# A change to a kernel

A Trainium2 kernel in raw Bass. Each change is traced through the code before it is run; then its result is given, and at the end why.

## The inputs

From the reference program:

~~~python
kernel_name = 'mk_gps_d1_gnn_r8_ed7cc2'
~~~

The reference program's inputs, by name, type and shape:

~~~text
x: float32 [6250, 256]
src: int32 [106250]
dst: int32 [106250]
L0_gnn_init_w1: float32 [2, 256, 128]
L0_gnn_w1: float32 [2, 128, 128]
L0_gnn_root_w1: float32 [2, 256, 128]
L0_gnn_b1: float32 [2, 128]
L0_gnn_init_w2: float32 [2, 128, 64]
L0_gnn_w2: float32 [2, 64, 64]
L0_gnn_root_w2: float32 [2, 128, 64]
L0_gnn_b2: float32 [2, 64]
L0_gnn_fc1_w: float32 [64, 128]
L0_gnn_fc1_b: float32 [128]
L0_gnn_fc2_w: float32 [128, 256]
L0_gnn_fc2_b: float32 [256]
L0_mix_wq: float32 [256, 256]
L0_mix_wk: float32 [256, 256]
L0_mix_wv: float32 [256, 256]
L0_mix_wo: float32 [256, 256]
L0_mix_bo: float32 [256]
L0_mix_ln_k_g: float32 [64]
L0_mix_ln_k_b: float32 [64]
L0_mix_ln_v_g: float32 [64]
L0_mix_ln_v_b: float32 [64]
L0_ffn_router_w1: float32 [256, 128]
L0_ffn_router_b1: float32 [128]
L0_ffn_router_w2: float32 [128, 6]
L0_ffn_router_b2: float32 [6]
L0_ffn_expert_w1: float32 [6, 256, 256]
L0_ffn_expert_b1: float32 [6, 256]
L0_ffn_expert_w2: float32 [6, 256, 256]
L0_ffn_expert_b2: float32 [6, 256]
L0_ffn_expert_w3: float32 [6, 256, 256]
L0_ffn_expert_b3: float32 [6, 256]
~~~

## The kernel

This version passes the check below. Parts that the changes do not touch are left out, as marked.

~~~python
from contextlib import ExitStack
import numpy as np
import concourse.bass as bass
from concourse import mybir
ALU = mybir.AluOpType
ACT = mybir.ActivationFunctionType
X = mybir.AxisListType.X
F32 = mybir.dt.float32
F16 = mybir.dt.float16
I32 = mybir.dt.int32
DVE = mybir.EngineType.DVE
PE = mybir.EngineType.PE
ACTE = mybir.EngineType.Activation
P = 128
# ... lines 15 to 17 left out
TILES = -(-N // P)
NP = TILES * P
LAST = N - (TILES - 1) * P
WIN = 448
WINS = NP // WIN
G = 8
COLS = G * TILES
# ... lines 25 to 32 left out
ROW = SUB * P
# ... lines 34 to 38 left out
STARTS = RUNS * HALF // STEP
BATCHES = TILES // SUB
PAIRS = WINS // 2
PG = GROUPS // PAIRS
NOWHERE = 8191
PIECES = 7
PT = TILES // PIECES
EPS = 1e-5
EXPERTS = 6
# ... lines 48 to 50 left out
REGION = -(-NP // SLOT) * SLOT
ROWW = D + 6
PACK = 7 * D + 4
# ... lines 54 to 57 left out
class Steps:
    def __init__(self, eng, sem, base=0):
        self.eng, self.sem, self.base, self.n = eng, sem, base, 0
    def done(self, ins):
        ins.then_inc(self.sem, 1)
        self.n += 1
    def settle(self):
        self.eng.wait_ge(self.sem, self.base + self.n)
# ... lines 66 to 68 left out
class Carve:
    def __init__(self, whole):
        self.whole, self.at = whole, 0
    def take(self, *shape, dt=F32):
        n = int(np.prod(shape))
        flat = self.whole[:, self.at:self.at + n]
# ... lines 75 to 83 left out
def gps_layer(nc, a, out):
    def dram(name, shape, dt):
        return nc.dram_tensor(name, shape, dt, kind="Internal").ap()
    fresh_d = dram("fresh_d", (P, TILES, 2, D), F16)
    adj_d = dram("adj_d", (WINS, P, TILES * WIN), F16)
    lin_d = dram("lin_d", (P * ROW,), I32)
    runs_d = dram("runs_d", (STARTS, P), I32)
    bounds_d = dram("bounds_d", (PAIRS, PG), I32)
    deg_d = dram("deg_d", (TILES, P), F32)
    dinv_d = dram("dinv_d", (TILES, P), F32)
    xnT_d = dram("xnT_d", (P, 2 * NP), F32)
    root1_d = dram("root1_d", (P, 2 * NP), F32)
    row_d = dram("row_d", (2 * (EXPERTS - 1) * REGION, ROWW), F32)
    part_d = dram("part_d", ((EXPERTS - 1) * REGION, ROWW), F32)
    pack_d = dram("pack_d", (EXPERTS, P, PACK), F32)
    with ExitStack() as whole:
        def sem(name):
            return whole.enter_context(nc.semaphore(name))
        def keep(name, shape, dt):
            return whole.enter_context(nc.sbuf_tensor(name, shape, dt))
        ident = keep("ident", [P, P], F32)
        dinv = keep("dinv", [P, TILES], F32)
# ... lines 106 to 116 stand in the diff
    E1 = 65
    x_all = words(other).rearrange("p (j f) -> p j f", f=D)
    scratch = Carve(words(split))
    key_x = scratch.take(RUNS)
    lane_of_x = scratch.take(RUNS)
    in_pair = scratch.take(PG)
    bounds = scratch.take(GROUPS * 2, dt=I32)
    w_root = scratch.take(2, 2, P)
    sums = scratch.take(4, E1)[0:E1]
    left = scratch.take(4, 64)[0:E1]
# ... lines 127 to 130 left out
    scratch.at = 4 * SUB * D
    dinv_w = scratch.take(WIN)
    rin = scratch.take(2, WIN)
    w_one = scratch.take(2, P)
    assert scratch.at <= 5 * SUB * D
    scratch.at = late = 5 * SUB * D
# ... lines 137 to 142 left out
    scratch.at = late
    hid = scratch.take(2, 2 * WIN)
    fresh = scratch.take(SUB * D).bitcast(F16).rearrange("p (u s c) -> p u s c", u=SUB, s=2)
    with ExitStack() as main:
        def sb(name, shape, dt=F32):
            return main.enter_context(nc.sbuf_tensor(name, shape, dt))
        iota_col = sb("iota_col", [P, COLS], F16)
        iota_two = sb("iota_two", [P, P, 2], F16)
        rel = sb("rel", [P, PAIRS, 2, PG])
        lane_two = sb("lane_two", [P, GROUPS, 2], F16)
# ... lines 153 to 158 left out
        def flag(engine):
            _, got = nc.values_load_multi_w_load_instructions(
                any_x[0:1, 0:1], engines=[engine], min_val=0, max_val=RUNS,
                skip_runtime_bounds_check_because="a count of at most half the runs")
            return got[0]
        with ExitStack() as mid:
            def tmp(name, shape, dt=F32):
                return mid.enter_context(nc.sbuf_tensor(name, shape, dt))
            def bank(name, shape):
                return mid.enter_context(nc.psum_tensor(name, shape, F32))
# ... lines 169 to 284 left out
            with nc.Block() as block:
                @block.sync
                def _(sp):
# ... lines 288 to 298 left out
                    sp.dma_start(lin_d.rearrange("(p x) -> p x", p=P), code_i).then_inc(e_lin, 16)
                    sp.wait_ge(e_lin, 16)
                    sp.dma_start(runs_d[:, :], bass.AP(lin_d.tensor, 0, [[STEP, STARTS], [1, P]])).then_inc(e_runs, 16)
# ... lines 302 to 312 left out
                    sp.dma_start(xin.rearrange("p (b r) -> p b r", r=P), bass.AP(lin_d.tensor, 0, [[HALF, P], [HALF * P, XB], [1, P]])).then_inc(x_in, 16)
                    sp.wait_ge(e_idx, 3)
                    sp.dma_start(bounds_d.rearrange("q p -> p q"), bound_i[:, :], allow_slow_non_contiguous=True).then_inc(e_bndd, 16)
                    for i in range(BATCHES):
                        if i == 3:
                            sp.wait_ge(e_deg, 1)
                            sp.dma_start(deg_d.rearrange("j n -> (j n)").rearrange("(q p d) -> p q d", p=PG, d=G), deg[:, :, :]).then_inc(e_degd, 16)
                            sp.wait_ge(e_bndd, 16)
                            sp.dma_start(first_i, bounds_d.rearrange("(o q) p -> o (q p)", o=1)).then_inc(e_bndb, 16)
                            sp.wait_ge(e_degd, 16)
                            sp.dma_start(by_tile[:, 0, :], deg_d[:, :]).then_inc(t_in, 16)
                        if i == BATCHES - 1:
                            sp.wait_ge(t_dn, 1)
                            sp.dma_start(dinv_d[:, :], by_tile[:, 1, :]).then_inc(t_dd, 16)
# ... lines 327 to 332 left out
                        for q, tiles in enumerate(quads):
                            if tiles[-1] // SUB == i:
                                n = len(tiles) * P
                                sp.wait_ge(f_re, 2 * (q + 1))
                                sp.dma_start(root1_d.rearrange("p (k n) -> p k n", k=2)[:, :, tiles[0] * P:tiles[0] * P + n], rt[:, q % 2, :, 0:n]).then_inc(f_rs[q % 2], 16)
# ... lines 338 to 344 left out
                def _(pool):
                    nc.gpsimd.iota(eights[:, :], [[G, GROUPS]], base=0, channel_multiplier=0, allow_small_or_imprecise_dtypes=True).then_inc(e_pool, 1)
                    nc.gpsimd.memset(ident[:, :], 0.0).then_inc(e_pool, 1)
# ... lines 348 to 366 left out
                def _(dve):
# ... lines 368 to 429 left out
                    def column(k):
                        e.then(nc.vector.tensor_scalar(hit[:, :, :], near_rel[:, :, :], k - 0.5, None, ALU.is_lt))
                        e.then(nc.vector.tensor_reduce(cum[:, :, k], hit[:, :, :], X, ALU.add))
# ... lines 433 to 439 left out
                    def flags():
                        nc.vector.tensor_tensor(deg[:, :, :], cum[:, :, 1:CUMS], cum[:, :, 0:G], ALU.subtract).then_inc(e_deg, 1)
# ... lines 442 to 488 left out
                    def long_way():
# ... lines 490 to 509 left out
                        with dve.Fori(0, ROW) as x:
                            dve.wait_ge(h_used, x + 1)
                            nc.vector.tensor_scalar(hot_lane[:, :], iota_col[:, 0:P], dst_f[:, bass.ds(x, 1)], None, ALU.is_equal)
                            nc.vector.tensor_scalar(hot_tile[:, :], iota_col[:, 0:TILES], tile_f[:, bass.ds(x, 1)], None, ALU.is_equal).then_inc(h_ready, 1)
# ... lines 514 to 553 left out
                    def low(j):
                        dve.wait_ge(f_hi, j + 1)
                        nc.vector.scalar_tensor_tensor(other[:, j, 1, :], row_bank(j)[:, 0:D], dinv[:, j:j + 1], other[:, j, 0, :], ALU.mult, ALU.subtract).then_inc(f_lo, 1)
# ... lines 557 to 644 left out
                def _(pe):
                    mm = nc.tensor.matmul
# ... lines 647 to 679 left out
                    def long_way():
# ... lines 681 to 690 left out
                        with pe.Fori(0, ROW) as x:
                            pe.wait_ge(h_ready, x + 1)
                            mm(h_ps[0][:, 0:TILES], hot_lane[:, :], hot_tile[:, :], start=False, stop=False, skip_group_check=True).then_inc(h_used, 1)
                        mm(h_ps[0][:, 0:TILES], none16[:, 0:P], none16[:, 0:TILES], start=False, stop=True, skip_group_check=True).then_inc(t_deg, 1)
                    def degrees():
# ... lines 696 to 699 left out
                        with pe.Else():
                            pe.wait_ge(t_in, 16)
                            nc.tensor.transpose(h_ps[0][:, 0:TILES], by_tile[:, 0, :], ident[0:TILES, 0:TILES]).then_inc(t_deg, 1)
# ... lines 703 to 747 left out
                    for j in range(STEPS):
# ... lines 749 to 756 left out
                        if j == DEG_AT + 3:
                            pe.wait_ge(t_v, DINV)
                            nc.tensor.transpose(h_ps[1][0:TILES, 0:P], dinv[:, :], ident[:, :]).then_inc(t_back, 1)
# ... lines 760 to 769 left out
                def _(act):
# ... lines 771 to 807 left out
                    def high(j):
                        act.wait_ge(f_h, j + 1)
                        act.wait_ge(f_xs, 32 * batch_done(j))
                        nc.scalar.activation(other[:, j, 0, :], row_bank(j)[:, 0:D], ACT.Copy, scale=dinv[:, j:j + 1]).then_inc(f_hi, 1)
# ... lines 812 to 830 left out
                        i, f = divmod(j - SUB, SUB)
                        if f == 0 and 0 <= i < BATCHES:
                            act.wait_ge(f_b, i + 1)
                            nc.scalar.activation(root[:, :, :], inv[:, :, :], ACT.Sqrt).then_inc(f_sq, 1)
                        if j >= LAG:
                            high(j - LAG)
            nc.clear_and_free_semaphores(early)
            nc.all_engine_barrier()
        def bank(name, shape):
            return main.enter_context(nc.psum_tensor(name, shape, F32))
# ... lines 841 to 847 stand in the diff
        lane_x = sb("lane_x", [P, P], F16)
        group_ps = [bank(f"group_ps{i}", [P, COLS]) for i in range(BANKS)]
        acc = [[bank(f"first_sum{b}{k}", [P, 512]) for k in range(2)] for b in range(2)]
        pj = [bank(f"pj0{k}", [P, 512]) for k in range(2)]
        TAKEN = (range(0, 3), range(3, SUB))
        HALVES = 2 * TILES
# ... lines 854 to 861 stand in the diff
        def turn_bounds(engine, turn_no):
            _, got = nc.values_load_multi_w_load_instructions(
                bounds[0:1, bass.ds(turn_no * (GPI * 2), GPI * 2)], engines=[engine], min_val=0, max_val=RUNS,
                skip_runtime_bounds_check_because="counts of at most all runs")
            return got
        def in_acc(k):
            return acc[0][k][0:64, :].rearrange("p (h d) -> p h d", h=2)
        with nc.Block() as block:
            @block.sync
            def _(sp):
                for s in b_stored + [z_rows]:
# ... lines 873 to 877 left out
                    sp.dma_start(ln_lr[64:E1, k, :], a[f"L0_mix_ln_{kind}_b"].rearrange("(o e) -> o e", o=1)).then_inc(t_w, 16)
                sp.dma_start(w_one[:, :, :], a["L0_gnn_w1"].rearrange("k f g -> f k g")).then_inc(t_w, 16)
                def rows_out(p):
                    sp.wait_ge(z_lo, (p + 1) * SUB + 2)
                    sp.dma_start(fresh_d[:, p * SUB:(p + 1) * SUB, :, :], fresh[:, :, :, :]).then_inc(z_rows, 16)
                for w in range(WINS):
                    b = w % 2
                    sp.wait_ge(z_hid, w + 1)
                    sp.dma_start(rin[:, :, :], root1_d.rearrange("p (k n) -> p k n", k=2)[:, :, w * WIN:(w + 1) * WIN]).then_inc(z_in, 16)
                    sp.dma_start(dinv_w[:, :], dinv_d.rearrange("h (o p) -> o (h p)", o=1)[:, w * WIN:(w + 1) * WIN].broadcast_to([P, WIN])).then_inc(z_in, 16)
# ... lines 888 to 902 stand in the diff
                act.sem_inc(b_free, BANKS)
                def turned_out(w, at):
                    g = w * PER + at
# ... lines 906 to 912 stand in the diff
                    act.wait_ge(z_pr, j + 1)
                    if u == 0:
                        act.wait_ge(z_rows, pair * 16 + 16)
                    nc.scalar.activation(fresh[:, u, 0, :], pj[u % 2][:, 0:D], ACT.Copy, scale=dinv[:, j:j + 1]).then_inc(z_hi, 1)
                def quick():
                    hooks = {13 + 6 * n: n for n in range(4)}
                    for w in range(WINS):
                        for at in range(PER):
                            turned_out(w, at)
# ... lines 922 to 937 left out
            def _(dve):
# ... lines 939 to 942 left out
                def group(pair, gp, u):
                    g = pair * PG + gp
                    dve.wait_ge(b_used, g + 1)
                    nc.vector.tensor_tensor(lanes[:, u % 4, :, :], iota_two[:, :, :],
                                            lane_two[:, bass.ds(g, 1), :].broadcast_to([P, P, 2]), ALU.is_equal)
                    for s in range(2):
                        nc.vector.tensor_scalar(place[:, 2 * u % RING + s, :], iota_col[:, 0:Q4],
                                                rel[:, :, :, :].rearrange("p q s g -> p (q s g)")[:, bass.ds(pair * (2 * PG) + gp + s * PG, 1)],
                                                None, ALU.is_equal).then_inc(b_ready, 1)
                def finished(pair, b):
                    w = pair * 2 + b
                    dve.wait_ge(z_sums, w + 1)
                    dve.wait_ge(z_in, pair * 64 + (b * 32 + 32))
                    v = Steps(dve, z_v, w * 4)
                    for k in range(2):
                        one = hid[:, k, b * WIN:(b + 1) * WIN]
                        v.then(nc.vector.tensor_tensor(one, acc[b][k][:, 0:WIN], dinv_w[:, :], ALU.mult))
                        v.then(nc.vector.tensor_tensor(one, one, rin[:, k, :], ALU.add))
                        m = nc.vector.tensor_scalar(one, one, 0.0, None, ALU.max)
                    m.then_inc(z_hid, 1)
                def rows(pair, u):
                    j = pair * SUB + u
                    hi, lo, ps = fresh[:, u, 0, :], fresh[:, u, 1, :], pj[u % 2][:, 0:D]
                    dve.wait_ge(z_hi, j + 1)
                    nc.vector.scalar_tensor_tensor(lo, ps, dinv[:, bass.ds(j, 1)], hi, ALU.mult, ALU.subtract).then_inc(z_lo, 1)
                def scales():
                    dve.wait_ge(t_w, 16 * 7)
                    for k in range(2):
                        nc.vector.tensor_scalar(ln_lr[0:64, k, :], ident[0:64, 0:64], ln_g[:, k:k + 1], None, ALU.mult).then_inc(t_ln, 1)
# ... lines 972 to 1009 left out
                def slow(pair):
                    with dve.Fori(0, 2 * TURNS) as t:
                        got = turn_bounds(DVE, pair * (2 * TURNS) + t)
                        for u in range(GPI):
                            gp = t * GPI + u
                            first, count = got[2 * u], got[2 * u + 1]
                            group(pair, gp, u)
                            with dve.If(count > 0):
                                with dve.Fori(0, count) as c:
                                    at = nc.s_assert_within(dve.snap(first + c * 2), 0, RUNS - 1)
                                    x = dve.snap(extras)
                                    dve.wait_ge(b_xused, x)
                                    nc.vector.tensor_scalar(x_key[:, :], key_x[:, bass.ds(at, 1)], of_pair[:, bass.ds(pair, 1)], None,
                                                            ALU.subtract).then_inc(b_xk, 1)
                                    dve.wait_ge(b_xk, x)
                                    nc.vector.tensor_scalar(place_x[:, :], iota_col[:, :], in_pair[:, bass.ds(gp, 1)], x_key[:, :],
                                                            ALU.add, ALU.is_equal)
                                    nc.vector.tensor_scalar(lane_x[:, :], iota_col[:, 0:P], lane_of_x[:, bass.ds(at, 1)], None,
# ... lines 1028 to 1035 left out
                with dve.If(more_edges > 0):
# ... lines 1037 to 1040 left out
                    with dve.Fori(0, PAIRS) as pair:
# ... lines 1042 to 1045 left out
            def _(pe):
                mm = nc.tensor.matmul
                more_edges = flag(PE)
                for s, n in ((b_used, RING // 2), (b_xused, 1), (z_hid, 1), (z_lo, 2)):
# ... lines 1050 to 1052 left out
                def opened(g, u):
                    pe.wait_ge(b_free, g + 1)
                    pe.wait_ge(b_ready, g * 2 + 1)
                    mm(group_ps[u % BANKS][:, 0:Q4], lanes[:, u % 4, :, 0], place[:, 2 * u % RING, :], start=True, stop=True, skip_group_check=True)
                def closed(g, u):
                    pe.wait_ge(b_ready, g * 2 + 2)
                    return mm(group_ps[u % BANKS][:, Q4:COLS], lanes[:, u % 4, :, 1], place[:, 2 * u % RING + 1, :], start=True, stop=True,
                              skip_group_check=True)
                def passed(pair, b, lo, hi):
                    w = pair * 2 + b
                    for n in range(lo, hi):
                        h, rest = divmod(n, 4)
                        if n == 0:
# ... lines 1066 to 1072 stand in the diff
                def projected(pair, b, u):
                    j = pair * SUB + u
                    if u == TAKEN[b][0]:
                        pe.wait_ge(z_hid, pair * 2 + (b + 2))
                        pe.wait_ge(t_w, 16 * 7)
                    pe.wait_ge(z_lo, j + 1)
                    for k in range(2):
                        m = mm(pj[u % 2][:, k * P:(k + 1) * P], hid[:, k, u * P:(u + 1) * P], w_one[:, k, :], start=True, stop=True)
                    m.then_inc(z_pr, 1)
                def wo_turned():
                    pe.wait_ge(t_w, 16 * 7)
                    for h in range(4):
                        for c in range(2):
                            m = nc.tensor.transpose(in_acc(h // 2)[:, h % 2, c * P:(c + 1) * P], w_o[:, c, h * 64:(h + 1) * 64], ident[:, :])
                    m.then_inc(m_pe, 1)
                def lefts():
                    pe.wait_ge(t_ln, 2)
                    for h in range(4):
                        m = mm(pj[0][0:E1, h * 64:(h + 1) * 64], sums[:, h, :], ln_lr[:, 0, :], start=True, stop=True)
                    m.then_inc(m_pe, 1)
                def boths():
                    pe.wait_ge(m_dve, LEFT_IN)
                    for h in range(4):
                        m = mm(pj[1][0:64, h * 64:(h + 1) * 64], left[:, h, :], ln_lr[:, 1, :], start=True, stop=True)
                    m.then_inc(m_pe, 1)
                def asked():
                    pe.wait_ge(m_dve, BOTH_IN)
                    for h in range(4):
                        m = mm(in_acc(h // 2)[:, h % 2, :], both[:, h, :], w_q[:, h, :], start=True, stop=True)
                    m.then_inc(m_pe, 1)
                def mixed():
                    pe.wait_ge(m_dve, QUERIES_IN)
                    for c in range(2):
                        for h in range(4):
                            m = mm(pj[c][:, 0:D], queries[:, h, c * P:(c + 1) * P], w_oT[:, h, :], start=(h == 0), stop=(h == 3))
                    m.then_inc(m_pe, 1)
                mixing = {3: wo_turned, 7: lefts, 15: boths, 24: asked, 35: mixed}
                def quick():
                    hooks = {10 + 6 * n: n for n in range(4)}
                    span = LAST_AT - FIRST
                    def quota(at, half):
                        x = max(0, min(2 * span, 2 * (at - FIRST) + half))
                        return x * 4 * TILES // (2 * span)
                    for w in range(WINS):
# ... lines 1117 to 1134 left out
                def slow(pair):
                    with pe.Fori(0, 2 * TURNS) as t:
                        got = turn_bounds(PE, pair * (2 * TURNS) + t)
                        for u in range(GPI):
# ... lines 1139 to 1142 left out
                            with pe.If(count > 0):
                                with pe.Fori(0, count) as c:
                                    x = pe.snap(extras)
                                    pe.wait_ge(b_xready, x)
                                    mm(group_ps[u % BANKS][:, :], lane_x[:, :], place_x[:, :], start=False, stop=False,
# ... lines 1148 to 1151 left out
                            mm(group_ps[u % BANKS][:, Q4:COLS], lanes[:, u % 4, :, 1], place[:, 2 * u % RING + 1, :], start=False, stop=True,
                               skip_group_check=True).then_inc(b_used, 1)
                    for b in range(2):
                        passed(pair, b, 0, 4 * TILES)
                        for u in TAKEN[b]:
                            projected(pair, b, u)
                with pe.If(more_edges > 0):
                    for at in sorted(mixing):
                        mixing[at]()
                    with pe.Fori(0, PAIRS) as pair:
# ... lines 1162 to 1168 stand in the diff
    BLOCKS = (2, 2, 1, 1, 1)
    LAST_PASS = len(BLOCKS) - 1
    TAKEN = (range(0, 3), range(3, SUB))
# ... lines 1172 to 1177 stand in the diff
        w_two = sb("w_two", [P, P])
        w_rtwo = sb("w_rtwo", [P, P])
        b_two = sb("b_two", [P, 1])
# ... lines 1181 to 1187 stand in the diff
        PJ = 3
        pj = [ph.enter_context(nc.psum_tensor(f"pj{i}", [P, 512], F32)) for i in range(PJ)]
        r2 = ph.enter_context(nc.psum_tensor("r2", [P, 512], F32))
        root_two = words(split)[:, NP:2 * NP]
        latent = words(other)[:, NP:2 * NP]
# ... lines 1193 to 1199 stand in the diff
        c_last = sem("c_last_rows_in")
        p_v, p_hid, q_pr, q_hi, q_lo, r_pr, r_cp = (
            sem(n) for n in ("p_steps", "p_hidden", "q_projected", "q_high", "q_low", "r2_projected", "r2_copied"))
        def half(t, buf):
            if BLOCKS[t] == 2:
                return SIDES[buf][:, :, :, :]
            return SIDES[buf][:, :, :, :].rearrange("p j s c -> p (j s c)")[:, 0:TILES * D].rearrange("p (j s c) -> p j s c", j=TILES, s=2)
# ... lines 1207 to 1227 stand in the diff
                act.wait_ge(c_z, 1)
                for k in range(2):
                    q = slice(H * k, H * k + H)
                    act.dma_start(w_two0[:, q], a["L0_gnn_init_w2"][k]).then_inc(c_in, 16)
                    act.dma_start(w_rtwo[:, q], a["L0_gnn_root_w2"][k]).then_inc(c_in, 16)
                    act.dma_start(w_two[q, q], a["L0_gnn_w2"][k]).then_inc(c_in, 16)
                    act.dma_start(b_two[q, :], a["L0_gnn_b2"][k].rearrange("(g o) -> g o", o=1)).then_inc(c_in, 16)
                act.wait_ge(c_z, 2)
                chunk = [P, FOLD, BLANK]
                for w in range(CHUNKS):
                    act.wait_ge(p_hid, w // 2 + 1)
                    for to, n in ((row_d, w), (part_d, w // 2)):
                        if to is row_d or w % 2 == 0:
# ... lines 1241 to 1243 left out
                with act.Fori(0, PAIRS) as pair:
                    for b in range(2):
                        act.wait_ge(r_pr, pair * 2 + (b + 1))
                        nc.scalar.activation(root_two[:, bass.ds((pair * 2 + b) * WIN, WIN)], r2[:, 0:WIN], ACT.Identity, bias=b_two[:, :]).then_inc(r_cp, 1)
                def column(name):
                    return a[name].rearrange("(g o) -> g o", o=1)
                def row(name, n):
                    return a[name].rearrange("(o g) -> o g", o=1).broadcast_to([P, n])
                to = Carve(params)
# ... lines 1253 to 1257 left out
                for part, of in ((fc1_b, column("L0_gnn_fc1_b")), (rb1, column("L0_ffn_router_b1")), (fc2, a["L0_gnn_fc2_w"][:, :]),
# ... lines 1259 to 1261 left out
                for e in range(EXPERTS):
                    for n in range(3):
                        act.dma_start(pack_d[e, :, n * 2 * D:(n + 1) * 2 * D].rearrange("p (c h) -> p c h", c=2),
# ... lines 1265 to 1269 left out
                    act.dma_start(pack_d[e, :, 6 * D + 4:PACK], a["L0_ffn_expert_b3"][e].rearrange("(o g) -> o g", o=1).broadcast_to([P, D])).then_inc(g_in, 16)
                act.wait_ge(g_in, 16 * (11 + 8 * EXPERTS + CHUNKS + CHUNKS // 2))
                act.dma_start(pack_d.rearrange("e p c -> p e c")[:, :, 6 * D:6 * D + 4], biases[:, :, :]).then_inc(g_in, 16)
                act.wait_ge(g_in, 16 * (12 + 8 * EXPERTS + CHUNKS + CHUNKS // 2))
            @block.tensor
            def _(pe):
# ... lines 1276 to 1278 left out
                def project(t, pair, b):
                    if t == 0:
                        pe.wait_ge(c_w, 2)
                    pe.wait_ge(p_hid, pair * 2 + (t * WINS + b + 1))
# ... lines 1283 to 1300 left out
                def window(t, pair, b, opening):
                    src = half(t, t % 2)
                    pe.wait_ge(p_acc[b], pair + (t * PAIRS + 1))
                    for i in range(PIECES):
# ... lines 1305 to 1315 left out
                        pe.wait_ge(p_in[i], pair * 32 + 16 * (t * WINS + b + 1))
# ... lines 1317 to 1322 left out
                        m.then_inc(p_free, 1)
                for t in range(LAST_PASS + 1):
                    if t > 0:
                        pe.wait_ge(q_lo, PJ + (t - 1) * TILES + (PIECES - 1) * PT)
# ... lines 1327 to 1332 left out
            def _(dve):
# ... lines 1334 to 1339 left out
                def rows(t, pair, b):
                    to = half(t + 1, (t + 1) % 2)
                    width = BLOCKS[t + 1] * P
                    for u in TAKEN[b]:
# ... lines 1344 to 1348 left out
                        nc.vector.tensor_scalar(hi, ps[:, 0:width], dinv[:, bass.ds(j, 1)], None, ALU.mult).then_inc(q_hi, 1)
                        dve.wait_ge(q_hi, j + (t * TILES + 1))
                        nc.vector.scalar_tensor_tensor(lo, ps[:, 0:width], dinv[:, bass.ds(j, 1)], hi, ALU.mult, ALU.subtract).then_inc(q_lo, 1)
                for t in range(LAST_PASS + 1):
                    K = BLOCKS[t]
                    done = 2 * WINS * sum(BLOCKS[:t])
                    with dve.Fori(0, PAIRS) as pair:
                        v = Steps(dve, p_v, pair * (4 * K) + done)
                        for b in range(2):
                            w = pair * 2 + b
                            dve.wait_ge(p_free, w * PIECES + (t * WINS + 2) * PIECES)
                            if K == 2:
                                dve.wait_ge(p_rin[b], pair * 16 + 16 * (t * PAIRS + 1))
# ... lines 1362 to 1373 left out
                            dve.sem_inc(p_acc[b], 1)
# ... lines 1375 to 1388 left out
def final(nc, a, out, sem, ident, mix, hidden, xnT_d, params, row_d, part_d, pack_d):
# ... lines 1390 to 1398 left out
    with ExitStack() as main:
        table = main.enter_context(nc.sbuf_tensor("table", [1, 2 * SLOTS, 3], I32))
        beyond = main.enter_context(nc.sbuf_tensor("beyond", [P, 2 * SLOTS, ST], I32))
        with ExitStack() as ph:
            def sb(name, shape, dt=F32):
                return ph.enter_context(nc.sbuf_tensor(name, shape, dt))
            def bank(name, shape):
                return ph.enter_context(nc.psum_tensor(name, shape, F32))
# ... lines 1407 to 1450 left out
            (l_xt, l_xT, l_xfree, l_pool, l_v, l_dT, l_dTc, l_rec, l_recc, l_sq, l_rs, l_xl, l_turn, l_turnc, l_rh, l_rhc, l_log,
             l_logc, l_ex, l_exd, l_ch, l_rank, l_idx, l_row, l_tab, l_sc) = (
                sem(n) for n in ("g_x_in", "g_xT_in", "g_x_used", "g_pool", "g_steps", "g_decoded", "g_decoded_copied", "g_recon", "g_recon_added",
# ... lines 1454 to 1466 left out
            with nc.Block() as block:
                @block.sync
                def _(sp):
                    def load(i, n):
# ... lines 1471 to 1473 left out
                        sp.dma_start(xt[:, 0:SUB - 1, :], a["x"][bass.ds(at, (SUB - 1) * P), :].rearrange("(j p) f -> p j f", p=P)).then_inc(l_xt, 16)
                        sp.dma_start(xt[0:n, SUB - 1, :], a["x"][bass.ds(behind, n), :]).then_inc(l_xt, 16)
                        sp.dma_start(xT[:, :, :], xnT_d.rearrange("p (k n) -> p k n", k=2)[:, :, bass.ds(at, ROW)]).then_inc(l_xT, 16)
# ... lines 1477 to 1481 left out
                def _(pool):
# ... lines 1483 to 1492 left out
                    for i in range(BATCHES):
                        pool.wait_ge(l_idx, i + 1)
                        pool.wait_ge(l_row, i + 1)
                        for u in range(SUB):
                            for n in range(2):
                                j = i * SUB + u
                                nc.gpsimd.indirect_dma_start(
                                    row_d[:, :], bass.IndirectOffsetOnAxis(ap=idx[:, j, n:n + 1], axis=0), rows[:, j, :], None).then_inc(l_sc, 16)
                @block.tensor
                def _(pe):
                    mm = nc.tensor.matmul
# ... lines 1504 to 1508 left out
                    def one(i):
                        if has(i, 0):
                            for h in range(HB):
                                pe.wait_ge(l_rhc, i * HB + h + 1)
                                mm(d_ps[h][:, :], fc1, hidden[:, bass.ds(i * ROW + h * WIN, WIN)], start=True, stop=True).then_inc(l_dT, 1)
                            pe.wait_ge(l_xT, i * 16 + 16)
                            for u in range(SUB):
# ... lines 1516 to 1520 left out
                                pe.wait_ge(l_dTc, i * HB + HB + 1 + (1 if u * P + P > WIN else 0))
                                mm(ps, dT[:, q], fc2, start=False, stop=True).then_inc(l_rec, 1)
# ... lines 1523 to 1533 left out
                        if has(i, 1):
                            j = i - 1
                            for u in range(SUB):
# ... lines 1537 to 1540 left out
                                nc.tensor.transpose(ps[:, P:D], xl[:, u, P:D], ident[:, :]).then_inc(l_turn, 1)
                            for h in range(HB):
                                pe.wait_ge(l_turnc, j * SUB + (SUB + (4 if h == 0 else SUB)))
                                pe.wait_ge(l_dTc, (HB * BATCHES if isinstance(i, int) and i >= BATCHES else i * HB + h + 1) + HB)
# ... lines 1545 to 1555 left out
                def _(act):
                    def one(i):
                        if has(i, 0):
                            for h in range(HB):
                                act.wait_ge(l_dT, i * HB + h + 1)
                                act.wait_ge(l_rec, i * SUB + SUB)
                                nc.scalar.activation(dT[:, h * WIN:(h + 1) * WIN], d_ps[h][:, :], ACT.Relu, bias=fc1_b).then_inc(l_dTc, 1)
                        if has(i, 1):
# ... lines 1564 to 1569 left out
                            for h in range(HB):
                                act.wait_ge(l_rh, j * HB + (HB + h + 1))
                                act.wait_ge(l_log, j + 1)
                                nc.scalar.activation(rhT[:, h * WIN:(h + 1) * WIN], d_ps[h][:, :], ACT.Relu, bias=rb1).then_inc(l_rhc, 1)
# ... lines 1574 to 1580 left out
                        if has(i, 0):
                            act.wait_ge(l_rs, i + 1)
                            act.wait_ge(l_turn, i * SUB)
                            for u in range(SUB):
                                at = i * SUB + u
                                nc.scalar.activation(xl[:, u, :], rows[:, bass.ds(at, 1), 0:D].rearrange("p o c -> p (o c)"), ACT.Identity,
                                                     scale=rows[:, bass.ds(at, 1), RSTD:RSTD + 1].rearrange("p o c -> p (o c)"),
                                                     bias=rows[:, bass.ds(at, 1), SHIFT:SHIFT + 1].rearrange("p o c -> p (o c)")).then_inc(l_xl, 1)
# ... lines 1589 to 1597 left out
                def _(dve):
# ... lines 1599 to 1616 left out
                    def one(i):
# ... lines 1618 to 1627 left out
                        if has(i, 2):
# ... lines 1629 to 1638 left out
                            ts(idx[:, bass.ds(j * SUB, SUB), 1], seat[:, :, 1], float(PAIR * REGION), None, ALU.add).then_inc(l_idx, 1)
# ... lines 1640 to 1741 left out
        experts(nc, out, sem, ident, table, beyond, row_d, part_d, pack_d)
def experts(nc, out, sem, ident, table, beyond, row_d, part_d, pack_d):
# ... lines 1744 to 1748 left out
    with ExitStack() as ph:
        def sb(name, shape, dt=F32):
            return ph.enter_context(nc.sbuf_tensor(name, shape, dt))
        def bank(name, shape):
            return ph.enter_context(nc.psum_tensor(name, shape, F32))
# ... lines 1754 to 1766 left out
        k_rows, k_base, k_pack, k_sent = ([sem(f"{n}{b}") for b in range(BUF)] for n in ("k_rows_in", "k_base_in", "k_weights_in", "k_scattered"))
        k_xl, k_turn, k_turnc, k_one, k_onec, k_two, k_twoc, k_out, k_bias, k_done, k_meta, k_idx = (
            sem(n) for n in ("k_normed", "k_turned", "k_turned_copied", "k_first", "k_first_copied", "k_second", "k_second_copied", "k_third",
# ... lines 1770 to 1777 left out
        with nc.Block() as block:
            @block.sync
            def _(sp):
# ... lines 1781 to 1786 left out
                def rows_in(s, b):
                    at = entry(s, 0)
                    sp.wait_ge(k_turn, s + 1)
                    sp.dma_start(rows[:, b, :, :], row_d[bass.ds(at, SLOT), :].rearrange("(t p) c -> p t c", p=P)).then_inc(k_rows[b], 16)
                def pack_in(s, b):
                    e = entry(s, 1)
                    sp.wait_ge(k_done, s * ST + ST)
                    sp.dma_start(pack[:, b, :], pack_d[bass.ds(e, 1), :, :].rearrange("o p c -> (o p) c")).then_inc(k_pack[b], 16)
                def base_in(s, b, of):
                    at = entry(s, 2)
                    sp.wait_ge(k_done, s * ST + ST)
                    sp.dma_start(base[:, b, :, :], of[bass.ds(at, SLOT), :].rearrange("(t p) c -> p t c", p=P)).then_inc(k_base[b], 16)
# ... lines 1799 to 1833 left out
            def _(dve):
# ... lines 1835 to 1839 left out
                def finished(q, b, second):
# ... lines 1841 to 1853 left out
                    nc.vector.tensor_tensor(idx[:, b, :], seat[:, b, :], beyond[:, bass.ds(s, 1), :].rearrange("p o t -> p (o t)"), ALU.add).then_inc(k_idx, 1)
# ... lines 1855 to 1888 left out
            def _(act):
# ... lines 1890 to 1893 left out
                def first(s, b):
# ... lines 1895 to 1922 left out
            def _(pe):
                mm = nc.tensor.matmul
# ... lines 1925 to 1931 left out
                def first(q, s, b):
# ... lines 1933 to 1993 left out
~~~

## The check

Each version is built for the chip and then run in the instruction-level simulator with its race detector on. The run must end, and the outputs must be finite and agree with the reference within bounds. A version can fail by a data race, a semaphore race, a deadlock, NaN or inf, wrong values, a read of memory that it has not written, or a refusal by the build. The simulator fills memory that was never written with NaN and refuses most reads of bytes that still belong to an earlier tile.

## Change 1, to the kernel above

~~~diff
--- before.py
+++ after.py
@@ -106,11 +106,13 @@
         mix = keep("mix", [P, 2, D], F32)
         split = keep("split", [P, TILES, 2, D], F16)
         other = keep("other", [P, TILES, 2, D], F16)
-        front(nc, a, sem, ident, dinv, mix, split, other, adj_d, lin_d, runs_d, bounds_d, deg_d, dinv_d, xnT_d, root1_d, fresh_d)
+        p_in = [sem(f"p_piece_in{i}") for i in range(PIECES)]
+        rows_stored = sem("rows_stored")
+        front(nc, a, sem, p_in, rows_stored, ident, dinv, mix, split, other, adj_d, lin_d, runs_d, bounds_d, deg_d, dinv_d, xnT_d, root1_d, fresh_d)
         params = keep("params", [P, PARAMS], F32)
-        passes(nc, a, sem, dinv, split, other, params, adj_d, dinv_d, root1_d, fresh_d, row_d, part_d, pack_d)
+        passes(nc, a, sem, p_in, rows_stored, dinv, split, other, params, adj_d, dinv_d, root1_d, fresh_d, row_d, part_d, pack_d)
         final(nc, a, out, sem, ident, mix, words(other)[:, NP:2 * NP], xnT_d, params, row_d, part_d, pack_d)
-def front(nc, a, sem, ident, dinv, mix, split, other, adj_d, lin_d, runs_d, bounds_d, deg_d, dinv_d, xnT_d, root1_d, fresh_d):
+def front(nc, a, sem, p_in, z_rows, ident, dinv, mix, split, other, adj_d, lin_d, runs_d, bounds_d, deg_d, dinv_d, xnT_d, root1_d, fresh_d):
     RING = 8
     BANKS = 4
     HEADS = 8
@@ -841,7 +843,7 @@
         PER = WIN // G
         FIRST, LAST_AT = 2, PER
         BANKS = 2
-        stage = sb("stage", [P, 2, TILES, WIN], F16)
+        stage = [main.enter_context(nc.sbuf_tensor("stage0", [P, TILES, WIN], F16, side="right")), sb("stage1", [P, TILES, WIN], F16)]
         place = sb("place", [P, RING, Q4], F16)
         lanes = sb("lanes", [P, RING // 2, P, 2], F16)
         place_x = sb("place_x", [P, COLS], F16)
@@ -854,8 +856,8 @@
         b_ready, b_used, b_free, b_xready, b_xused, b_xk = (
             sem(n) for n in ("b_onehots_ready", "b_onehots_used", "b_bank_free", "b_extra_ready", "b_extra_used", "b_extra_key"))
         b_stored = [sem(f"b_window_stored{i}") for i in range(2)]
-        z_in, z_sums, z_v, z_hid, z_pr, z_hi, z_lo, z_rows, z_back = (
-            sem(n) for n in ("z_root_in", "z_window_summed", "z_steps", "z_hidden", "z_projected", "z_high", "z_low", "z_rows_stored", "z_rows_back"))
+        z_in, z_sums, z_v, z_hid, z_pr, z_hi, z_lo, z_back = (
+            sem(n) for n in ("z_root_in", "z_window_summed", "z_steps", "z_hidden", "z_projected", "z_high", "z_low", "z_rows_back"))
         t_w, t_ln, m_pe, m_dve = (sem(n) for n in ("t_weights", "t_ln", "m_products", "m_copied"))
         WO_TURNED, LEFT, BOTH, QUERIES, MIXED = 1, 2, 3, 4, 5
         WO_IN, LEFT_IN, BOTH_IN, QUERIES_IN = 1, 2, 3, 4
@@ -888,15 +890,19 @@
                     if w >= 3 and w % 2 == 1:
                         rows_out((w - 3) // 2)
                     sp.wait_ge(b_free, (w + 1) * PER + BANKS)
-                    sp.dma_start(adj_d[w], stage[:, b, :, :].rearrange("p h n -> p (h n)")).then_inc(b_stored[b], 16)
+                    sp.dma_start(adj_d[w], stage[b][:, :, :].rearrange("p h n -> p (h n)")).then_inc(b_stored[b], 16)
+                sp.wait_ge(z_sums, WINS - 1)
+                for s in b_stored:
+                    sp.wait_ge(s, 16 * (PAIRS + 1))
+                for i in range(PIECES):
+                    sp.dma_start(stage[0][:, i * PT:(i + 1) * PT, :].rearrange("p t n -> p (t n)"), adj_d[0, :, i * PT * WIN:(i + 1) * PT * WIN]).then_inc(p_in[i], 16)
                 for p in range(PAIRS - 3):
                     sp.wait_ge(z_rows, 16 * (p + 2))
                     sp.dma_start(split[:, p * SUB:(p + 1) * SUB, :, :], fresh_d[:, p * SUB:(p + 1) * SUB, :, :]).then_inc(z_back, 16)
                 rows_out(PAIRS - 1)
-                sp.wait_ge(z_rows, 16 * (PAIRS + 1))
                 sp.wait_ge(z_back, 16 * (PAIRS - 3))
-                for s in b_stored:
-                    sp.wait_ge(s, 16 * (PAIRS + 1))
+                for i in range(PIECES):
+                    sp.wait_ge(p_in[i], 16)
             @block.scalar
             def _(act):
                 more_edges = flag(ACTE)
@@ -906,7 +912,7 @@
                     if at == 0:
                         act.wait_ge(b_stored[w % 2], 16 * (w // 2 + 1))
                     act.wait_ge(b_used, g + (1 + RING // 2))
-                    nc.scalar.activation(stage[:, w % 2, :, at * G:(at + 1) * G], group_ps[g % BANKS][:, :].rearrange("p (d h) -> p h d", d=G),
+                    nc.scalar.activation(stage[w % 2][:, :, at * G:(at + 1) * G], group_ps[g % BANKS][:, :].rearrange("p (d h) -> p h d", d=G),
                                          ACT.Copy).then_inc(b_free, 1)
                 def high(pair, u):
                     j = pair * SUB + u
@@ -1066,7 +1072,7 @@
                             pe.wait_ge(b_free, (w + 1) * PER + BANKS)
                             pe.wait_ge(z_hid, max(w, 1) if isinstance(w, int) else w + 1)
                         k, half = divmod(rest, 2)
-                        m = mm(acc[b][k][:, 0:WIN], other[:, h, half, k * P:(k + 1) * P], stage[:, b, h, :],
+                        m = mm(acc[b][k][:, 0:WIN], other[:, h, half, k * P:(k + 1) * P], stage[b][:, h, :],
                                start=(h == 0 and half == 0), stop=(h == TILES - 1 and half == 1), skip_group_check=True)
                         if n == 4 * TILES - 1:
                             m.then_inc(z_sums, 1)
@@ -1162,7 +1168,7 @@
                         slow(pair)
                 with pe.Else():
                     quick()
-def passes(nc, a, sem, dinv, split, other, params, adj_d, dinv_d, root1_d, fresh_d, row_d, part_d, pack_d):
+def passes(nc, a, sem, p_in, rows_stored, dinv, split, other, params, adj_d, dinv_d, root1_d, fresh_d, row_d, part_d, pack_d):
     H = P // 2
     LATER = 2
     SIDES = (split, other)
@@ -1172,6 +1178,7 @@
     with ExitStack() as ph:
         def sb(name, shape, dt=F32):
             return ph.enter_context(nc.sbuf_tensor(name, shape, dt))
+        ring = ph.enter_context(nc.sbuf_tensor("ring", [P, PIECES, PT, WIN], F16, side="right"))
         dinv_b = sb("dinv_b", [P, NP])
         w_one = sb("w_one", [P, 2, P])
         w_two0 = sb("w_two0", [P, P])
@@ -1181,7 +1188,6 @@
         rin = sb("rin", [P, 2, 2, WIN])
         biases = sb("biases", [P, EXPERTS, 4])
         blank = sb("blank", [P, BLANK])
-        ring = sb("ring", [P, PIECES, PT, WIN], F16)
         tmp = sb("tmp", [P, 2, WIN])
         hid = sb("hid", [P, 2, 2 * WIN])
         acc = [[ph.enter_context(nc.psum_tensor(f"acc{b}{k}", [P, WIN], F32)) for k in range(2)] for b in range(2)]
@@ -1193,7 +1199,6 @@
         c_z, c_in, c_w = sem("c_zeroed"), sem("c_loaded"), sem("c_weights")
         b_in = sem("dinv_b_in")
         g_in = sem("g_weights")
-        p_in = [sem(f"p_piece_in{i}") for i in range(PIECES)]
         p_free = sem("p_pieces_used")
         p_rin = [sem(f"p_root_in{i}") for i in range(2)]
         p_acc = [sem(f"p_acc_free{b}") for b in range(2)]
@@ -1207,21 +1212,29 @@
         with nc.Block() as block:
             @block.sync
             def _(sp):
+                def column(t, pair, b):
+                    w = pair * 2 + b if isinstance(pair, int) else sp.snap(pair * 2 + b)
+                    if BLOCKS[t] == 2:
+                        at = w * WIN if isinstance(w, int) else sp.snap(w * WIN)
+                        sp.wait_ge(p_acc[b], pair + (t * PAIRS + 1))
+                        sp.dma_start(rin[:, b, :, :], root1_d.rearrange("p (k n) -> p k n", k=2)[:, :, bass.ds(at, WIN)]).then_inc(p_rin[b], 16)
+                    if t == 0 and isinstance(w, int) and w == 0:
+                        return
+                    for i in range(PIECES):
+                        sp.wait_ge(p_free, pair * (2 * PIECES) + ((t * WINS + b) * PIECES + i + 1))
+                        sp.dma_start(ring[:, i, :, :].rearrange("p t n -> p (t n)"),
+                                     adj_d[bass.ds(w, 1), :, i * PT * WIN:(i + 1) * PT * WIN].rearrange("o p x -> (o p) x")).then_inc(p_in[i], 16)
                 for t in range(LAST_PASS + 1):
-                    with sp.Fori(0, PAIRS) as pair:
+                    if t == 0:
                         for b in range(2):
-                            w = sp.snap(pair * 2 + b)
-                            if BLOCKS[t] == 2:
-                                at = sp.snap(w * WIN)
-                                sp.wait_ge(p_acc[b], pair + (t * PAIRS + 1))
-                                sp.dma_start(rin[:, b, :, :], root1_d.rearrange("p (k n) -> p k n", k=2)[:, :, bass.ds(at, WIN)]).then_inc(p_rin[b], 16)
-                            for i in range(PIECES):
-                                sp.wait_ge(p_free, pair * (2 * PIECES) + ((t * WINS + b) * PIECES + i + 1))
-                                sp.dma_start(ring[:, i, :, :].rearrange("p t n -> p (t n)"),
-                                             adj_d[bass.ds(w, 1), :, i * PT * WIN:(i + 1) * PT * WIN].rearrange("o p x -> (o p) x")).then_inc(p_in[i], 16)
+                            column(t, 0, b)
+                    with sp.Fori(1 if t == 0 else 0, PAIRS) as pair:
+                        for b in range(2):
+                            column(t, pair, b)
             @block.scalar
             def _(act):
                 act.sem_inc(r_cp, 1)
+                act.wait_ge(rows_stored, 16 * (PAIRS + 1))
                 act.dma_start(split[:, (PAIRS - 3) * SUB:TILES, :, :], fresh_d[:, (PAIRS - 3) * SUB:TILES, :, :]).then_inc(c_last, 16)
                 act.dma_start(dinv_b[:, :], dinv_d.rearrange("h (o p) -> o (h p)", o=1).broadcast_to([P, NP])).then_inc(b_in, 16)
                 act.dma_start(w_one[:, :, :], a["L0_gnn_w1"].rearrange("k f g -> f k g")).then_inc(c_in, 16)
~~~

### Trace

1. The diff, hunk by hunk.
 - Caller: `p_in` (7 semaphores) and `rows_stored` are created before `front` and handed to both phases. In `front`, `rows_stored` is named `z_rows`.
 - `stage` becomes two tensors, `stage0` on `side="right"` and `stage1` on the left.
 - `z_rows` leaves the local semaphore list.
 - SP end of `front`: waits on `z_sums` and `b_stored`, seven loads of `adj_d[0]` into `stage[0]`, the final `z_rows` wait removed, `p_in` waits added.
 - ACT and PE index `stage[b]` instead of `stage[:, b]`.
 - `passes`: `ring` moves to the right side and the local `p_in` goes.
 - SP loop in `passes` becomes `column`, skipping the window 0 load; pair 0 of pass 0 is unrolled, the rest is `Fori(1, PAIRS)`.
 - ACT in `passes` waits `rows_stored` at `16 * (PAIRS + 1)`.

2. Sizes. A pair of windows is 896 = 7·128 nodes, so SUB = 7. `hid` takes 4·448 = 1792 words, and the assert and the scratch layout fit D = 256, so one batch is 1792 words. `hid` is then batch 5 and `fresh` batch 6 of `split`, which is consistent with 7 batches: TILES = 49, PAIRS = 7, WINS = 14, PT = 7. PAIRS is otherwise kept symbolic where it matters.

3. Does `ring` hold the bytes loaded into `stage0`? `stage0` is 49·448·2 = 43904 bytes per partition and `ring` is 7·7·448·2 = 43904. Each is the only printed right-side tensor of its phase, and `stage0` is freed with `main` before `passes` opens. Both therefore start at the same right-side address. `stage[0][:, i*PT:(i+1)*PT, :]` is piece i at byte offset i·7·448·2, the same as `ring[:, i, :, :]`. The source `adj_d[0, :, i*PT*WIN:...]` uses the same column order as the former load. `params` and the tensors of `passes` come from the left, so they do not cover it while everything fits. The total is unchanged in both phases: two halves in `front`, one ring in `passes`.

4. Is `stage[0]` free when the prefetch writes it? Its last user is window w = WINS-2 = 12. ACT writes for window 12 precede the store of window 12, which waits `b_free`. The store reads `stage[0]`, and `sp.wait_ge(s, 16 * (PAIRS + 1))` asks for 128: the base of 16 (window 0's ACT wait already needs `16*(0//2+1)` = 16) plus 7 stores. PE reads window 12 and its last matmul carries `z_sums` to 13 = WINS-1. The Trainium skill's TensorE page says matmuls complete in program order, so 13 covers all reads of windows 0 to 12. Window 13 reads `stage[1]`, a separate tensor. Closed.

5. Is `adj_d[0]` landed before it is read back? Full `b_stored[0]` = 128 covers window 0's store. The DMA page of the Trainium skill warns that only the full completion count orders a dependent DMA, and this is the full count of all stores on that semaphore. The `b_stored[1]` wait likewise remains before the block ends, so later loads of odd windows are ordered too.

6. Can the earlier `z_sums` wait deadlock, since `rows_out(PAIRS - 1)` now follows it? PE needs for window 12: `b_free`, `z_hid`, and projections of earlier pairs. ACT `high` for pair 5 waits `z_rows` 96, given by base 16 and `rows_out(0..4)`, the last issued at w = 11. Pair 6 waits 112, which needs `rows_out(5)`, issued at w = 13 inside the SP loop. The `rin` loads for all 14 windows are issued in that loop. Nothing PE requires for `z_sums` = 13 comes after the new wait. In the slow path the pair's `passed` for b = 0 precedes its projections, so the answer is the same.

7. Read-backs into `split` batches 0..3 wait `16 * (p + 2)` as before and only start later. `fresh` at batch 6 and `dinv_w` at batch 4 are outside their target. No new overlap.

8. The removed `z_rows` wait leaves the store of `fresh` into `fresh_d` for pair 6 in flight across the block end. Which accesses could meet it? It reads `split` batch 6 and writes `fresh_d`. The first printed writer of that `split` region in `passes` is ACT's tail load, which also reads `fresh_d`; it now follows `act.wait_ge(rows_stored, 16 * (PAIRS + 1))` = 128, i.e. base 16 plus 7 stores. `root_two` overlaps batch 6 too, but is written by ACT much later in its stream. `rows` in pass 0 writes `half(1, 1)`, which is `other`; pass 1 writes `split` only behind PE work that consumed the tail. `split` is a `keep` tensor, so it stays allocated. Stores on this semaphore are serial: store p+1 needs `z_lo` of rows whose ACT writes waited for store p. The count 128 has one meaning.

9. `p_in` values. Window 0: 16 from `front`, and SP waits for 16 on all seven before its block ends. PE at t=0, pair=0, b=0 waits 16: met. Window 1 adds to 32, the wait is 32. Middle, t=0, pair=3, b=0: 96+16 = 112, six loads before it plus its own, 7·16 = 112. The final pass, t=4, pair=6, b=1: 192+16·(56+2) = 1120 = 70·16, and 70 windows are loaded. The early clear list `early` belongs to the middle scope and its construction is left out; the names are created outside it.

10. `p_free` gates. DVE's wait `(t*WINS+2)*PIECES` after window 0 gives 14, so the base is 7. Window 1, piece i waits 8+i: piece i of window 0 was consumed. Skipping window 0's waits of 1..7 loses only waits satisfied by the base. `Fori(1, PAIRS)` starts with pair 1: w = 2, wait 14+i+1, correct. Later passes start at 0.

11. Python-integer branch: pair 0 gives w = 0 or 1 as ints, `at` = 0 or 448, `bass.ds(1, 1)` keeps the leading axis for the rearrange. `rin` is loaded for w = 0 before the `return`, so `p_rin[0]` still counts all pairs.

12. Semaphore supply: eight are alive earlier in `front`, none are new in number. The peak cannot be formed from the printed lines, and growth is small.

13. Weighing. The riskiest new access is the read of `ring` bytes that were written under `stage0`'s name; equal size, the same side and the end waits on `p_in` close it. The in-flight `fresh` store is closed by ACT's `rows_stored` wait. No fault was found; what remains is the builder's treatment of right-side allocation and left-out semaphore handling. The forecast is a pass.

Verdict before the run: it passes the check (chance of passing: 86 in 100).

### Result

The version read memory that it had not written, or went out of bounds.

~~~text
RuntimeError: Attempt to read data for sbuf tensor ring (id: 77) accessed memory that's potentially conflicting with
  - stage0 (line 846, 
~~~

## Trying a fix

The cut message refuses a read of sbuf tensor `ring` (id 77) because bytes conflict with `stage0`, allocated at line 846. At the end of `front`, SP loads `adj_d[0]` into `stage[0]`, seven pieces. In `passes`, `column` returns before writing window 0 into `ring`, and PE reads those pieces after `p_in` reaches 16. The change declares two tensors: `stage0` closes with `main`, then `ring` opens over it. Equal addresses and 43904 bytes each do not carry writes from one tensor to the other. The repair can supply one allocation that outlives `main`, with `ring` as its view. A separate stack starts it where `stage0` starts now and ends it after `passes`, sparing the earlier scopes and `final` the space. `split`, which holds `fresh`, already comes from `keep`.

~~~diff
--- before.py
+++ after.py
@@ -109,9 +109,10 @@
         p_in = [sem(f"p_piece_in{i}") for i in range(PIECES)]
         rows_stored = sem("rows_stored")
-        front(nc, a, sem, p_in, rows_stored, ident, dinv, mix, split, other, adj_d, lin_d, runs_d, bounds_d, deg_d, dinv_d, xnT_d, root1_d, fresh_d)
-        params = keep("params", [P, PARAMS], F32)
-        passes(nc, a, sem, p_in, rows_stored, dinv, split, other, params, adj_d, dinv_d, root1_d, fresh_d, row_d, part_d, pack_d)
+        with ExitStack() as carried:
+            stage0 = front(nc, a, sem, carried, p_in, rows_stored, ident, dinv, mix, split, other, adj_d, lin_d, runs_d, bounds_d, deg_d, dinv_d, xnT_d, root1_d, fresh_d)
+            params = keep("params", [P, PARAMS], F32)
+            passes(nc, a, sem, stage0, p_in, rows_stored, dinv, split, other, params, adj_d, dinv_d, root1_d, fresh_d, row_d, part_d, pack_d)
         final(nc, a, out, sem, ident, mix, words(other)[:, NP:2 * NP], xnT_d, params, row_d, part_d, pack_d)
-def front(nc, a, sem, p_in, z_rows, ident, dinv, mix, split, other, adj_d, lin_d, runs_d, bounds_d, deg_d, dinv_d, xnT_d, root1_d, fresh_d):
+def front(nc, a, sem, carried, p_in, z_rows, ident, dinv, mix, split, other, adj_d, lin_d, runs_d, bounds_d, deg_d, dinv_d, xnT_d, root1_d, fresh_d):
     RING = 8
     BANKS = 4
@@ -844,5 +845,5 @@
         FIRST, LAST_AT = 2, PER
         BANKS = 2
-        stage = [main.enter_context(nc.sbuf_tensor("stage0", [P, TILES, WIN], F16, side="right")), sb("stage1", [P, TILES, WIN], F16)]
+        stage = [carried.enter_context(nc.sbuf_tensor("stage0", [P, TILES, WIN], F16, side="right")), sb("stage1", [P, TILES, WIN], F16)]
         place = sb("place", [P, RING, Q4], F16)
         lanes = sb("lanes", [P, RING // 2, P, 2], F16)
@@ -1169,5 +1170,6 @@
                 with pe.Else():
                     quick()
-def passes(nc, a, sem, p_in, rows_stored, dinv, split, other, params, adj_d, dinv_d, root1_d, fresh_d, row_d, part_d, pack_d):
+    return stage[0]
+def passes(nc, a, sem, stage0, p_in, rows_stored, dinv, split, other, params, adj_d, dinv_d, root1_d, fresh_d, row_d, part_d, pack_d):
     H = P // 2
     LATER = 2
@@ -1179,5 +1181,5 @@
         def sb(name, shape, dt=F32):
             return ph.enter_context(nc.sbuf_tensor(name, shape, dt))
-        ring = ph.enter_context(nc.sbuf_tensor("ring", [P, PIECES, PT, WIN], F16, side="right"))
+        ring = stage0[:, :, :].rearrange("p (i t) n -> p i t n", i=PIECES)
         dinv_b = sb("dinv_b", [P, NP])
         w_one = sb("w_one", [P, 2, P])
~~~

Window 0 is now written and read in one live tensor, and the view maps piece i onto tiles i*PT to (i+1)*PT, so the refusal should go. Semaphore counts are unchanged, and both phases keep the same space total. Left-out PE lines likely only slice `ring`, which a view allows. The risks are the allocator refusing a right-side tensor that outlives `main`, and a race or count fault that the first stop hid. These weigh less than the closed fault. Chance of passing: 83 in 100.

The patched version passed the check.

The run confirms that one `stage0`, kept on `carried` and viewed as `ring`, passes the check; it was not run on a chip. The patch removes the ownership fault, adds no wait and keeps the prefetch. It changes no printed load, wait or count: if the two right-side allocations of the failing version share one start, the accesses are the same and only the refusal is gone. What it adds is that the shared place is now guaranteed. That PE reads the pieces, and that it only slices `ring`, rests on left-out lines: the printed PE lines show just the `p_in` wait. The hunks were tested only together.

## Why change 1 failed

The deciding rule comes from the stated check: most reads of bytes that still belong to an earlier tile are refused, whatever they hold. Before the change, SP loaded window 0 into `ring` inside `passes`, like every other window, so each piece had a writer under the name it was read by.

With one live tensor, placement no longer rests on two allocations coinciding. On a chip, which knows addresses and not tensor names, the failing version would likely compute the right values if both right-side allocations share one start, as the code suggests (not run).

The trace in hindsight. Step 3 went wrong. It asked "Does `ring` hold the bytes loaded into `stage0`?" and answered with addresses and sizes alone. It noted that "`stage0` is freed with `main` before `passes` opens", which is the deciding fact, yet took it as harmless. Ownership was never tested, although the check states that most reads of bytes that still belong to an earlier tile are refused.

Step 13 repeated the error by letting "equal size, the same side and the end waits on `p_in`" close the riskiest access; those settle place and time, not ownership. The patched version passes with the same end waits and counts, and differs in ownership alone.

Step 12 holds as far as the code is printed: the names only move, and its eight alive earlier in `front` are the seven of `p_in` and `rows_stored`. The recounted `p_in`, `p_free` and `z_rows` values in steps 6, 9 and 10 hold, given the starting counts of `p_free` and `z_rows`, which are inferred from the printed waits because the lines that set them are left out.

To carry over. When a prefetch fills a buffer in one phase and another phase reads it, check that both use one live tensor; equal size, side and semaphore counts do not carry the ownership across a free and a new allocation in this simulator.
